# A change to a kernel

A Trainium2 kernel in raw Bass. Each change is traced through the code before it is run; then its result is given, and at the end why.

## The inputs

From the reference program:

~~~python
kernel_name = 'mk_dlrm_tower_d1_rec_r8_a422c8'
~~~

The reference program's inputs, by name, type and shape:

~~~text
r_dense_x: float32 [512, 128]
ids: int32 [512, 26]
tbl_0: float32 [125000, 128]
tbl_1: float32 [12500, 128]
tbl_2: float32 [12500, 128]
tbl_3: float32 [1250, 128]
tbl_4: float32 [1250, 128]
tbl_5: float32 [1000, 128]
tbl_6: float32 [1000, 128]
tbl_7: float32 [12500, 128]
tbl_8: float32 [12500, 128]
tbl_9: float32 [12500, 128]
tbl_10: float32 [12500, 128]
tbl_11: float32 [1000, 128]
tbl_12: float32 [1000, 128]
tbl_13: float32 [12500, 128]
tbl_14: float32 [1250, 128]
tbl_15: float32 [1250, 128]
tbl_16: float32 [1000, 128]
tbl_17: float32 [1000, 128]
tbl_18: float32 [1000, 128]
tbl_19: float32 [1000, 128]
tbl_20: float32 [1250, 128]
tbl_21: float32 [12500, 128]
tbl_22: float32 [1250, 128]
tbl_23: float32 [1250, 128]
tbl_24: float32 [1250, 128]
tbl_25: float32 [1250, 128]
W_top1: float32 [479, 512]
b_top1: float32 [512]
W_top2: float32 [512, 256]
b_top2: float32 [256]
W_top3: float32 [256, 1]
~~~

## The kernel

This version passes the check below.

~~~python
import numpy as np
import concourse.bass as bass
from concourse import mybir
from contextlib import ExitStack
B = 512
D = 128
F = 26
NF = F + 1
PAIRS = NF * (NF - 1) // 2
H1, H2 = 512, 256
P = 128
QP = 32
QUADS = P // QP
PICKED = [5, 6, 11, 12]
GATHERED = [f for f in range(F) if f not in PICKED]
VECTORS = GATHERED + [F] + PICKED
PICKED_ROWS = 1000
PICK_K = 8
PICK_P = PICKED_ROWS // PICK_K
TILE_B = 128
TURNS = B // TILE_B
UNIT_B = 64
UNITS = TILE_B // UNIT_B
FPG = P // UNIT_B
GATHERS = len(GATHERED) // FPG
SLOTS = UNITS * GATHERS
GPT = 4
TPT = -(-GATHERS // GPT)
TILES = UNITS * TPT
ET_BANKS = 3
HX = 1 + len(PICKED)
CLASS_B = UNIT_B // QUADS
GW = 28
JB = GW // QUADS
N1 = H1 // P
N2 = H2 // P
LAST = TURNS - 1
def interaction_kernel(nc, x, ids, base, picked_ids, picked_row, picked_tables, table, w1z, w1x, b1, w2, b2, w3, out):
    fp32 = mybir.dt.float32
    bf16 = mybir.dt.bfloat16
    fp16 = mybir.dt.float16
    i32 = mybir.dt.int32
    ALU = mybir.AluOpType
    ACT = mybir.ActivationFunctionType
    ctx = ExitStack()
    with ctx:
        def sb(name, shape, dt=fp32):
            return ctx.enter_context(nc.sbuf_tensor(name, shape, dt))
        def pb(name, shape):
            return ctx.enter_context(nc.psum_tensor(name, shape, fp32))
        def sem(name):
            return ctx.enter_context(nc.semaphore(name))
        ids_sb = sb("ids_sb", [P, TURNS * SLOTS], i32)
        base_sb = sb("base_sb", [P, GATHERS], i32)
        idx_all = sb("idx_all", [P, (TURNS + 1) * SLOTS], i32)
        idx_now = sb("idx_now", [P, UNITS, GATHERS], i32)
        rows = sb("rows", [P, SLOTS, D])
        pid_i = sb("pid_i", [PICK_P, len(PICKED) * B], i32)
        pid = sb("pid", [PICK_P, len(PICKED) * B], fp16)
        prow = sb("prow", [PICK_P, PICK_K])
        tab = [sb(f"tab{k}", [PICK_P, PICK_K, D]) for k in range(len(PICKED))]
        res = [sb(f"res{k}", [PICK_P, PICK_K, D]) for k in range(2)]
        low = [sb(f"low{k}", [PICK_P, PICK_K, D], bf16) for k in range(2)]
        onehot = [sb(f"onehot{k}", [PICK_P, PICK_K, B], bf16) for k in range(2)]
        x_rows = sb("x_rows", [P, B // P, D])
        hx = sb("hx", [P, HX, B])
        ident = sb("ident", [P, P])
        ct = sb("ct", [P, UNITS, UNIT_B, QP])
        z = sb("z", [P, JB, TILE_B])
        w1z_sb = sb("w1z_sb", [P, JB, H1])
        w1x_sb = sb("w1x_sb", [D, H1])
        w2_sb = sb("w2_sb", [P, N1, H2])
        w3_sb = sb("w3_sb", [P, N2])
        b1_sb = sb("b1_sb", [P, N1])
        b2_sb = sb("b2_sb", [P, N2])
        h1 = sb("h1", [P, N1, TILE_B])
        h2 = sb("h2", [P, N2, TILE_B])
        y_sb = sb("y_sb", [1, TILE_B + B])
        p_et = [pb(f"p_et{k}", [P, 512]) for k in range(ET_BANKS)]
        p_gram = [pb(f"p_gram{u}", [P, CLASS_B, GW]) for u in range(UNITS)]
        p_mlp = [pb(f"p_mlp{k}", [P, 4, TILE_B]) for k in range(3)]
        p_h1 = [p_mlp[n * 2 // N1][:, n % (N1 // 2), :] for n in range(N1)]
        p_h2 = [p_mlp[2][:, 0, :], p_mlp[0][:, 2, :]]
        p_y = p_mlp[2][0:1, 1, :]
        s_ids = sem("s_ids")
        s_pid = sem("s_pid")
        s_tab = [sem(f"s_tab{k}") for k in range(len(PICKED))]
        s_x = sem("s_x")
        s_w = sem("s_w")
        s_idx_all = sem("s_idx_all")
        s_idx = [sem(f"s_idx{u}") for u in range(UNITS)]
        s_units = sem("s_units")
        s_row = [sem(f"s_row{g}") for g in range(SLOTS)]
        s_ident = sem("s_ident")
        s_zero = sem("s_zero")
        s_pid16 = sem("s_pid16")
        s_res = sem("s_res")
        s_low = sem("s_low")
        s_onehot = sem("s_onehot")
        s_picked = sem("s_picked")
        s_xp = sem("s_xp")
        s_hx = sem("s_hx")
        s_et = [sem(f"s_et{t}") for t in range(TILES)]
        s_ct = [sem(f"s_ct{t}") for t in range(TILES)]
        s_cx = [sem(f"s_cx{u}") for u in range(UNITS)]
        s_gram = [sem(f"s_gram{u}") for u in range(UNITS)]
        s_z_dve = [sem(f"s_z_dve{u}") for u in range(UNITS)]
        s_z_act = [sem(f"s_z_act{u}") for u in range(UNITS)]
        s_h1p = [sem(f"s_h1p{k}") for k in range(2)]
        s_h1_dve = sem("s_h1_dve")
        s_h1_act = sem("s_h1_act")
        s_h2p = sem("s_h2p")
        s_h2_dve = sem("s_h2_dve")
        s_h2_act = sem("s_h2_act")
        s_yp = sem("s_yp")
        s_y = sem("s_y")
        s_out = sem("s_out")
        block = ctx.enter_context(nc.Block())
        def done(i):
            return i + 2
        def y_done(m):
            return m + 3
        def gathers_of(t):
            return range(t * GPT, min((t + 1) * GPT, GATHERS))
        def samples_of(m):
            if isinstance(m, int) and m >= LAST:
                return slice((m - LAST) * UNIT_B, (m - LAST + 1) * UNIT_B)
            return slice(0, TILE_B)
        def copy_tiles(engine, copy, mine, i, u):
            engine.wait_ge(s_gram[u], done(i - 1))
            for t in range(TPT):
                tile = u * TPT + t
                if tile % 2 != mine:
                    continue
                engine.wait_ge(s_et[tile], done(i))
                f0, n = t * GPT * FPG, FPG * len(gathers_of(t))
                src = p_et[tile % ET_BANKS][:, 0:n * UNIT_B].rearrange("p (f s) -> p s f", s=UNIT_B)
                copy(ct[:, u, :, f0:f0 + n], src).then_inc(s_ct[tile], 1)
        def copy_z(engine, copy, i, u, classes, finished):
            engine.wait_ge(s_gram[u], done(i))
            engine.wait_ge(s_h1p[0], done(i - 1))
            for s in classes:
                for j in range(QUADS):
                    b0 = u * UNIT_B + s * CLASS_B
                    last = copy(z[QP * j:QP * (j + 1), :, b0:b0 + CLASS_B],
                                p_gram[u][QP * s:QP * (s + 1), :, JB * j:JB * (j + 1)].rearrange("p b g -> p g b"))
            last.then_inc(finished[u], 1)
        @block.sync
        def _(sp):
            sp.dma_start(ids_sb[:], ids).then_inc(s_ids, 16)
            sp.dma_start(pid_i[:], picked_ids.broadcast_to([PICK_P, len(PICKED) * B])).then_inc(s_pid, 16)
            for k in range(0, len(PICKED)):
                sp.dma_start(tab[k][:], picked_tables[k]).then_inc(s_tab[k], 16)
            sp.dma_start(w1z_sb[:], w1z).then_inc(s_w, 16)
            sp.dma_start(w2_sb[:], w2).then_inc(s_w, 16)
            sp.wait_ge(s_y, y_done(LAST + 1))
            sp.dma_start(out, y_sb[:, TILE_B:]).then_inc(s_out, 16)
            sp.wait_ge(s_out, 16)
        @block.gpsimd
        def _(pool):
            nc.gpsimd.memset(ident[:], 0.0).then_inc(s_ident, 1)
            pool.wait_ge(s_ident, 1)
            nc.gpsimd.affine_select(out=ident[:], in_=ident[:], compare_op=ALU.not_equal, fill=1.0, base=0,
                                    pattern=[[-1, P]], channel_multiplier=1).then_inc(s_ident, 1)
            with pool.Fori(0, TURNS) as i:
                for u in range(UNITS):
                    pool.wait_ge(s_idx[u], i + 1)
                    pool.sem_inc(s_units, 1)
                    for g in range(GATHERS):
                        slot = u * GATHERS + g
                        pool.indirect_dma_start(
                            out=rows[:, slot, :], out_offset=None, in_=table,
                            in_offset=bass.IndirectOffsetOnAxis(ap=idx_now[:, u, g:g + 1], axis=0),
                        ).then_inc(s_row[slot], 16)
        @block.vector
        def _(dve):
            nc.vector.memset(idx_all[:, TURNS * SLOTS:], 0).then_inc(s_idx_all, 1)
            dve.wait_ge(s_ids, 32)
            nc.vector.tensor_tensor(
                idx_all[:, 0:TURNS * SLOTS].rearrange("p (v g) -> p v g", g=GATHERS),
                ids_sb[:].rearrange("p (v g) -> p v g", g=GATHERS),
                base_sb[:].rearrange("p (a g) -> p a g", a=1).broadcast_to([P, TURNS * UNITS, GATHERS]),
                ALU.add).then_inc(s_idx_all, 1)
            dve.wait_ge(s_idx_all, 2)
            for u in range(UNITS):
                nc.vector.tensor_copy(idx_now[:, u, :], idx_all[:, u * GATHERS:(u + 1) * GATHERS]).then_inc(s_idx[u], 1)
            for s in [*s_ct[0::2], *s_z_dve, s_y]:
                dve.sem_inc(s, 1)
            nc.vector.memset(h1[:], 0.0).then_inc(s_h1_dve, 1)
            nc.vector.memset(ct[:], 0.0).then_inc(s_zero, 1)
            for k in range(len(PICKED)):
                if k >= 2:
                    dve.wait_ge(s_picked, k - 1)
                dve.wait_ge(s_tab[k], 16)
                top = tab[k][:].bitcast(bf16).rearrange("p k (d h) -> p k d h", h=2)[:, :, :, 1]
                mid = res[k % 2][:].bitcast(bf16).rearrange("p k (d h) -> p k d h", h=2)[:, :, :, 1]
                nc.vector.tensor_tensor(res[k % 2][:], tab[k][:], top, ALU.subtract).then_inc(s_res, 1)
                if k == 0:
                    dve.wait_ge(s_pid16, 1)
                for c in range(PICK_K):
                    nc.vector.tensor_scalar(onehot[k % 2][:, c, :], pid[:, k * B:(k + 1) * B], prow[:, c:c + 1], None,
                                            ALU.is_equal).then_inc(s_onehot, 1)
                    if c == 0:
                        dve.wait_ge(s_res, k + 1)
                        nc.vector.tensor_tensor(low[k % 2][:], res[k % 2][:], mid, ALU.subtract).then_inc(s_low, 1)
            def relu_h1(m):
                c = samples_of(m)
                dve.wait_ge(s_h2p, done(m - 1))
                dve.wait_ge(s_h1p[0], done(m))
                for n in range(N1 // 2):
                    last = nc.vector.tensor_scalar(h1[:, n, c], p_h1[n][:, c], b1_sb[:, n:n + 1], 0.0, ALU.add, ALU.max)
                last.then_inc(s_h1_dve, 1)
            def relu_h2(m):
                c = samples_of(m)
                dve.wait_ge(s_yp, y_done(m - 1))
                dve.wait_ge(s_h2p, done(m))
                nc.vector.tensor_scalar(h2[:, 0, c], p_h2[0][:, c], b2_sb[:, 0:1], 0.0, ALU.add,
                                        ALU.max).then_inc(s_h2_dve, 1)
            def copy_y(m, at, n):
                dve.wait_ge(s_yp, y_done(m))
                nc.vector.tensor_copy(y_sb[0:1, at], p_y[:, samples_of(m)]).then_inc(s_y, 1)
            def unit(i, u, more):
                copy_tiles(dve, nc.vector.tensor_copy, 0, i, u)
                if more:
                    for t in range(TPT):
                        dve.wait_ge(s_et[u * TPT + t], done(i))
                    nc.vector.tensor_copy(idx_now[:, u, :], idx_all[:, bass.ds((i + 1) * SLOTS + u * GATHERS, GATHERS)])\
                        .then_inc(s_idx[u], 1)
                copy_z(dve, nc.vector.tensor_copy, i, u, range(0, QUADS, 2), s_z_dve)
            dve.wait_ge(s_zero, 1)
            dve.wait_ge(s_w, 16 * 6)
            with dve.Fori(0, LAST) as i:
                for u in range(UNITS):
                    unit(i, u, True)
                relu_h2(i - 1)
                relu_h1(i)
                copy_y(i - 1, bass.ds(i * TILE_B, TILE_B), TILE_B)
            unit(LAST, 0, False)
            relu_h2(LAST - 1)
            relu_h1(LAST)
            copy_y(LAST - 1, slice(LAST * TILE_B, TURNS * TILE_B), TILE_B)
            relu_h2(LAST)
            copy_y(LAST, slice(TURNS * TILE_B, TURNS * TILE_B + UNIT_B), UNIT_B)
            unit(LAST, 1, False)
            relu_h1(LAST + 1)
            relu_h2(LAST + 1)
            copy_y(LAST + 1, slice(TURNS * TILE_B + UNIT_B, (TURNS + 1) * TILE_B), UNIT_B)
        @block.scalar
        def _(act):
            act.dma_start(base_sb[:], base).then_inc(s_ids, 16)
            act.dma_start(prow[:], picked_row).then_inc(s_pid, 16)
            act.dma_start(x_rows[:], x).then_inc(s_x, 16)
            act.dma_start(w1x_sb[:], w1x).then_inc(s_w, 16)
            act.dma_start(w3_sb[:], w3).then_inc(s_w, 16)
            act.dma_start(b1_sb[:], b1).then_inc(s_w, 16)
            act.dma_start(b2_sb[:], b2).then_inc(s_w, 16)
            for s in [*s_ct[1::2], *s_cx, *s_z_act, s_h1_act]:
                act.sem_inc(s, 1)
            act.wait_ge(s_pid, 32)
            nc.scalar.copy(pid[:], pid_i[:]).then_inc(s_pid16, 1)
            act.wait_ge(s_xp, 1)
            nc.scalar.copy(hx[:, 0, :], p_mlp[2][:].rearrange("p n b -> p (n b)")).then_inc(s_hx, 1)
            for k in range(len(PICKED)):
                act.wait_ge(s_picked, k + 1)
                nc.scalar.copy(hx[:, 1 + k, :], p_et[k % ET_BANKS][:]).then_inc(s_hx, 1)
            def relu_h1(m):
                c = samples_of(m)
                act.wait_ge(s_h2p, done(m - 1))
                act.wait_ge(s_h1p[1], done(m))
                for n in range(N1 // 2, N1):
                    last = nc.scalar.activation(h1[:, n, c], p_h1[n][:, c], ACT.Relu, bias=b1_sb[:, n:n + 1])
                last.then_inc(s_h1_act, 1)
            def relu_h2(m):
                c = samples_of(m)
                act.wait_ge(s_yp, y_done(m - 1))
                act.wait_ge(s_h2p, done(m))
                nc.scalar.activation(h2[:, 1, c], p_h2[1][:, c], ACT.Relu, bias=b2_sb[:, 1:2]).then_inc(s_h2_act, 1)
            def unit(i, u):
                act.wait_ge(s_gram[u], done(i - 1))
                nc.scalar.copy(ct[:, u, :, len(GATHERED):NF],
                               hx[:, :, bass.ds(i * TILE_B + u * UNIT_B, UNIT_B)].rearrange("p v s -> p s v"))\
                    .then_inc(s_cx[u], 1)
                copy_tiles(act, nc.scalar.copy, 1, i, u)
                copy_z(act, nc.scalar.copy, i, u, range(1, QUADS, 2), s_z_act)
            act.wait_ge(s_zero, 1)
            act.wait_ge(s_hx, HX)
            act.wait_ge(s_w, 16 * 6)
            with act.Fori(0, LAST) as i:
                for u in range(UNITS):
                    unit(i, u)
                relu_h2(i - 1)
                relu_h1(i)
            unit(LAST, 0)
            relu_h2(LAST - 1)
            relu_h1(LAST)
            relu_h2(LAST)
            unit(LAST, 1)
            relu_h1(LAST + 1)
            relu_h2(LAST + 1)
        @block.tensor
        def _(pe):
            for s in [*s_et, *s_gram, *s_h1p, s_yp]:
                pe.sem_inc(s, 1)
            pe.wait_ge(s_ident, 2)
            pe.wait_ge(s_x, 16)
            for t in range(B // P):
                last = nc.tensor.transpose(p_mlp[2][:, t, :], x_rows[:, t, :], ident[:])
            last.then_inc(s_xp, 1)
            for k in range(len(PICKED)):
                if k >= ET_BANKS:
                    pe.wait_ge(s_hx, 2 + k - ET_BANKS)
                top = tab[k][:].bitcast(bf16).rearrange("p k (d h) -> p k d h", h=2)[:, :, :, 1]
                mid = res[k % 2][:].bitcast(bf16).rearrange("p k (d h) -> p k d h", h=2)[:, :, :, 1]
                for c in range(PICK_K):
                    pe.wait_ge(s_onehot, k * PICK_K + c + 1)
                    for n, part in enumerate((top, mid, low[k % 2])):
                        if c == 0 and n == 1:
                            pe.wait_ge(s_res, k + 1)
                        if c == 0 and n == 2:
                            pe.wait_ge(s_low, k + 1)
                        last = nc.tensor.matmul(p_et[k % ET_BANKS][:], part[:, c, :], onehot[k % 2][:, c, :],
                                                start=(c == 0 and n == 0), stop=(c == PICK_K - 1 and n == 2))
                last.then_inc(s_picked, 1)
            def transposes(i, u):
                for t in range(TPT):
                    tile = u * TPT + t
                    before = (tile - ET_BANKS) % TILES
                    pe.wait_ge(s_ct[before], done(i) if before < tile else done(i - 1))
                    for k, g in enumerate(gathers_of(t)):
                        slot = u * GATHERS + g
                        pe.wait_ge(s_row[slot], 16 * (i + 1))
                        last = nc.tensor.transpose(p_et[tile % ET_BANKS][:, k * P:(k + 1) * P], rows[:, slot, :],
                                                   ident[:])
                    last.then_inc(s_et[tile], 1)
            def products(i, u):
                for t in range(TPT):
                    pe.wait_ge(s_ct[u * TPT + t], done(i))
                pe.wait_ge(s_cx[u], done(i))
                pe.wait_ge(s_z_dve[u], done(i - 1))
                pe.wait_ge(s_z_act[u], done(i - 1))
                for b in range(CLASS_B):
                    for s in range(QUADS):
                        v = ct[:, u, s * CLASS_B + b, :]
                        last = nc.tensor.matmul(p_gram[u][QP * s:QP * (s + 1), b, :], v, v[:, 0:GW],
                                                start=True, stop=True)
                last.then_inc(s_gram[u], 1)
            def layer1(m, units, x_at):
                c = samples_of(m)
                turn = LAST if isinstance(m, int) else m
                pe.wait_ge(s_h1_act, done(m - 1))
                for n in [*range(N1 // 2, N1), *range(N1 // 2)]:
                    if n == 0:
                        pe.wait_ge(s_h1_dve, done(m - 1))
                        pe.wait_ge(s_h2_act, done(m - 1))
                    nc.tensor.matmul(p_h1[n][:, c], w1x_sb[:, n * P:(n + 1) * P], hx[:, 0, x_at],
                                     start=True, stop=False)
                    if n == N1 // 2:
                        for u in units:
                            pe.wait_ge(s_z_dve[u], done(turn))
                            pe.wait_ge(s_z_act[u], done(turn))
                    for g in range(JB):
                        last = nc.tensor.matmul(p_h1[n][:, c], w1z_sb[:, g, n * P:(n + 1) * P], z[:, g, c],
                                                start=False, stop=(g == JB - 1))
                    if n == N1 - 1:
                        last.then_inc(s_h1p[1], 1)
                last.then_inc(s_h1p[0], 1)
            def layer2(m):
                c = samples_of(m)
                pe.wait_ge(s_y, y_done(m - 1))
                pe.wait_ge(s_h1_dve, done(m))
                pe.wait_ge(s_h1_act, done(m))
                for n in range(N2):
                    for k in range(N1):
                        last = nc.tensor.matmul(p_h2[n][:, c], w2_sb[:, k, n * P:(n + 1) * P], h1[:, k, c],
                                                start=(k == 0), stop=(k == N1 - 1))
                last.then_inc(s_h2p, 1)
            def layer3(m):
                c = samples_of(m)
                pe.wait_ge(s_h2_dve, done(m))
                pe.wait_ge(s_h2_act, done(m))
                for k in range(N2):
                    last = nc.tensor.matmul(p_y[:, c], w3_sb[:, k:k + 1], h2[:, k, c],
                                            start=(k == 0), stop=(k == N2 - 1))
                last.then_inc(s_yp, 1)
            pe.wait_ge(s_hx, HX)
            pe.wait_ge(s_w, 16 * 6)
            with pe.Fori(0, LAST) as i:
                for u in range(UNITS):
                    transposes(i, u)
                    products(i, u)
                layer2(i - 1)
                layer1(i, range(UNITS), bass.ds(i * TILE_B, TILE_B))
                layer3(i - 1)
            x_at = LAST * TILE_B
            transposes(LAST, 0)
            products(LAST, 0)
            layer2(LAST - 1)
            layer1(LAST, [0], slice(x_at, x_at + UNIT_B))
            layer3(LAST - 1)
            layer2(LAST)
            layer3(LAST)
            transposes(LAST, 1)
            products(LAST, 1)
            layer1(LAST + 1, [1], slice(x_at + UNIT_B, x_at + TILE_B))
            layer2(LAST + 1)
            layer3(LAST + 1)
def kernel(**inputs):
    import concourse.bacc as bacc
    from concourse.bass_utils import run_bass_kernel_spmd
    a = {k: np.asarray(v) for k, v in inputs.items()}
    tables = [a[f"tbl_{f}"] for f in GATHERED]
    starts = np.cumsum([0] + [t.shape[0] for t in tables[:-1]])
    ids = a["ids"][:, GATHERED].reshape(B // UNIT_B, UNIT_B, GATHERS, FPG).transpose(3, 1, 0, 2)
    base = np.repeat(starts.reshape(GATHERS, FPG).T, UNIT_B, axis=0).astype(np.int32)
    low, high = np.triu_indices(NF, k=1)
    pair = np.full((NF, NF), PAIRS)
    pair[low, high] = pair[high, low] = np.arange(PAIRS)
    rows = np.full((QUADS, QP, JB), PAIRS)
    for f in range(NF):
        for g in range(f + 1, NF):
            rows[g // JB, f, g % JB] = pair[VECTORS[f], VECTORS[g]]
    w1 = a["W_top1"]
    padded = np.concatenate([w1[:PAIRS], np.zeros((1, H1), w1.dtype)])
    arrays = {
        "x": a["r_dense_x"].reshape(B // P, P, D).transpose(1, 0, 2),
        "ids": ids.reshape(P, TURNS * SLOTS),
        "base": base,
        "picked_ids": a["ids"][:, PICKED].T.reshape(1, -1),
        "picked_row": np.arange(PICKED_ROWS, dtype=np.float32).reshape(PICK_P, PICK_K),
        "picked_tables": np.stack([a[f"tbl_{f}"].reshape(PICK_P, PICK_K, D) for f in PICKED]),
        "table": np.concatenate(tables),
        "w1z": padded[rows.reshape(P, JB)],
        "w1x": w1[PAIRS:],
        "b1": a["b_top1"].reshape(N1, P).T,
        "w2": a["W_top2"].reshape(N1, P, H2).transpose(1, 0, 2),
        "b2": a["b_top2"].reshape(N2, P).T,
        "w3": a["W_top3"].reshape(N2, P).T,
    }
    arrays = {k: np.ascontiguousarray(v) for k, v in arrays.items()}
    nc = bacc.Bacc("TRN2", target_bir_lowering=False, num_devices=1)
    args = [nc.dram_tensor(k, v.shape, mybir.dt.from_np(v.dtype), kind="ExternalInput").ap() for k, v in arrays.items()]
    out = nc.dram_tensor("y", (1, B), mybir.dt.float32, kind="ExternalOutput").ap()
    interaction_kernel(nc, *args, out)
    r = run_bass_kernel_spmd(nc, [arrays], core_ids=[0])
    return r.results[0]["y"].reshape(B, 1)
~~~

## The check

Each version is built for the chip and then run in the instruction-level simulator with its race detector on. The run must end, and the outputs must be finite and agree with the reference within bounds. A version can fail by a data race, a semaphore race, a deadlock, NaN or inf, wrong values, a read of memory that it has not written, or a refusal by the build. The simulator fills memory that was never written with NaN and refuses most reads of bytes that still belong to an earlier tile. The race detector takes semaphore waits and drains, with what follows from them, as order. Queue order serves between TensorE's matmuls and transposes, except in the row-tile case below; on another engine it does not order a compute instruction's write after an earlier compute instruction's read, whatever the distance. It also counts as data races, when nothing orders them, two engines on one PSUM bank and 32-partition quadrant, reads included; two matmuls from different row tiles of one tiling mode into one bank and quadrant; and two Pool instructions in which different Q7 cores both read or both write the same 16 partitions, the cores being counted from each operand's start partition. A wait on an engine's compute instruction covers its earlier compute instructions. Most reads of SBUF or PSUM bytes last written under another tensor's name are refused, padding included.

## Change 1, to the kernel above

~~~diff
--- before.py
+++ after.py
@@ -27,8 +27,8 @@
 GPT = 4
 TPT = -(-GATHERS // GPT)
 TILES = UNITS * TPT
-ET_BANKS = 3
-HX = 1 + len(PICKED)
+ET_BANKS = 2
+HALF = len(PICKED) // 2
 CLASS_B = UNIT_B // QUADS
 GW = 28
 JB = GW // QUADS
@@ -55,15 +55,16 @@
         idx_all = sb("idx_all", [P, (TURNS + 1) * SLOTS], i32)
         idx_now = sb("idx_now", [P, UNITS, GATHERS], i32)
         rows = sb("rows", [P, SLOTS, D])
-        pid_i = sb("pid_i", [PICK_P, len(PICKED) * B], i32)
-        pid = sb("pid", [PICK_P, len(PICKED) * B], fp16)
+        pid_i = sb("pid_i", [PICK_P, TURNS, len(PICKED) * TILE_B], i32)
+        pid = sb("pid", [PICK_P, TURNS + 1, len(PICKED) * TILE_B], fp16)
         prow = sb("prow", [PICK_P, PICK_K])
         tab = [sb(f"tab{k}", [PICK_P, PICK_K, D]) for k in range(len(PICKED))]
-        res = [sb(f"res{k}", [PICK_P, PICK_K, D]) for k in range(2)]
-        low = [sb(f"low{k}", [PICK_P, PICK_K, D], bf16) for k in range(2)]
-        onehot = [sb(f"onehot{k}", [PICK_P, PICK_K, B], bf16) for k in range(2)]
+        res = [sb(f"res{k}", [PICK_P, PICK_K, D]) for k in range(len(PICKED))]
+        low = [sb(f"low{k}", [PICK_P, PICK_K, D], bf16) for k in range(len(PICKED))]
+        onehot = [sb(f"onehot{k}", [PICK_P, PICK_K, TILE_B], bf16) for k in range(len(PICKED))]
+        picked = sb("picked", [P, len(PICKED), TILE_B])
         x_rows = sb("x_rows", [P, B // P, D])
-        hx = sb("hx", [P, HX, B])
+        xt = sb("xt", [P, B])
         ident = sb("ident", [P, P])
         ct = sb("ct", [P, UNITS, UNIT_B, QP])
         z = sb("z", [P, JB, TILE_B])
@@ -75,15 +76,17 @@
         b2_sb = sb("b2_sb", [P, N2])
         h1 = sb("h1", [P, N1, TILE_B])
         h2 = sb("h2", [P, N2, TILE_B])
-        y_sb = sb("y_sb", [1, TILE_B + B])
+        y_sb = sb("y_sb", [1, B])
         p_et = [pb(f"p_et{k}", [P, 512]) for k in range(ET_BANKS)]
         p_gram = [pb(f"p_gram{u}", [P, CLASS_B, GW]) for u in range(UNITS)]
+        p_pick = pb("p_pick", [P, len(PICKED), TILE_B])
         p_mlp = [pb(f"p_mlp{k}", [P, 4, TILE_B]) for k in range(3)]
         p_h1 = [p_mlp[n * 2 // N1][:, n % (N1 // 2), :] for n in range(N1)]
         p_h2 = [p_mlp[2][:, 0, :], p_mlp[0][:, 2, :]]
         p_y = p_mlp[2][0:1, 1, :]
         s_ids = sem("s_ids")
-        s_pid = sem("s_pid")
+        s_prow = sem("s_prow")
+        s_pid = [sem(f"s_pid{t}") for t in range(TURNS)]
         s_tab = [sem(f"s_tab{k}") for k in range(len(PICKED))]
         s_x = sem("s_x")
         s_w = sem("s_w")
@@ -94,12 +97,13 @@
         s_ident = sem("s_ident")
         s_zero = sem("s_zero")
         s_pid16 = sem("s_pid16")
-        s_res = sem("s_res")
-        s_low = sem("s_low")
-        s_onehot = sem("s_onehot")
-        s_picked = sem("s_picked")
+        s_res = [sem(f"s_res{k}") for k in range(len(PICKED))]
+        s_low = [sem(f"s_low{k}") for k in range(len(PICKED))]
         s_xp = sem("s_xp")
-        s_hx = sem("s_hx")
+        s_xt = sem("s_xt")
+        s_onehot = [sem(f"s_onehot{k}") for k in range(len(PICKED))]
+        s_picked = [sem(f"s_picked{k}") for k in range(len(PICKED))]
+        s_stage = [sem(f"s_stage{h}") for h in range(2)]
         s_et = [sem(f"s_et{t}") for t in range(TILES)]
         s_ct = [sem(f"s_ct{t}") for t in range(TILES)]
         s_cx = [sem(f"s_cx{u}") for u in range(UNITS)]
@@ -118,14 +122,16 @@
         block = ctx.enter_context(nc.Block())
         def done(i):
             return i + 2
-        def y_done(m):
-            return m + 3
         def gathers_of(t):
             return range(t * GPT, min((t + 1) * GPT, GATHERS))
         def samples_of(m):
             if isinstance(m, int) and m >= LAST:
                 return slice((m - LAST) * UNIT_B, (m - LAST + 1) * UNIT_B)
             return slice(0, TILE_B)
+        def top_half(t):
+            return t[:].bitcast(bf16).rearrange("p k (d h) -> p k d h", h=2)[:, :, :, 1]
+        def one_turn(t, i):
+            return t[:, i, :] if isinstance(i, int) else t[:, bass.ds(i, 1), :].rearrange("p a n -> p (a n)")
         def copy_tiles(engine, copy, mine, i, u):
             engine.wait_ge(s_gram[u], done(i - 1))
             for t in range(TPT):
@@ -148,13 +154,21 @@
         @block.sync
         def _(sp):
             sp.dma_start(ids_sb[:], ids).then_inc(s_ids, 16)
-            sp.dma_start(pid_i[:], picked_ids.broadcast_to([PICK_P, len(PICKED) * B])).then_inc(s_pid, 16)
-            for k in range(0, len(PICKED)):
+            for k in range(len(PICKED)):
                 sp.dma_start(tab[k][:], picked_tables[k]).then_inc(s_tab[k], 16)
+                if k == 0:
+                    sp.dma_start(x_rows[:], x).then_inc(s_x, 16)
+            for t in range(1, TURNS):
+                sp.dma_start(pid_i[:, t, :], picked_ids[t:t + 1, :].broadcast_to([PICK_P, len(PICKED) * TILE_B]))\
+                    .then_inc(s_pid[t], 16)
+            sp.dma_start(w1x_sb[:], w1x).then_inc(s_w, 16)
             sp.dma_start(w1z_sb[:], w1z).then_inc(s_w, 16)
             sp.dma_start(w2_sb[:], w2).then_inc(s_w, 16)
-            sp.wait_ge(s_y, y_done(LAST + 1))
-            sp.dma_start(out, y_sb[:, TILE_B:]).then_inc(s_out, 16)
+            sp.dma_start(w3_sb[:], w3).then_inc(s_w, 16)
+            sp.dma_start(b1_sb[:], b1).then_inc(s_w, 16)
+            sp.dma_start(b2_sb[:], b2).then_inc(s_w, 16)
+            sp.wait_ge(s_y, done(LAST + 1))
+            sp.dma_start(out, y_sb[:]).then_inc(s_out, 16)
             sp.wait_ge(s_out, 16)
         @block.gpsimd
         def _(pool):
@@ -184,25 +198,25 @@
             dve.wait_ge(s_idx_all, 2)
             for u in range(UNITS):
                 nc.vector.tensor_copy(idx_now[:, u, :], idx_all[:, u * GATHERS:(u + 1) * GATHERS]).then_inc(s_idx[u], 1)
-            for s in [*s_ct[0::2], *s_z_dve, s_y]:
+            nc.vector.memset(ct[:, :, :, NF:QP], 0.0).then_inc(s_zero, 1)
+            nc.vector.memset(pid[:, TURNS, :], 0.0).then_inc(s_zero, 1)
+            for s in [*s_ct[0::2], *s_z_dve, s_y, s_h1_dve, s_h2_dve]:
                 dve.sem_inc(s, 1)
-            nc.vector.memset(h1[:], 0.0).then_inc(s_h1_dve, 1)
-            nc.vector.memset(ct[:], 0.0).then_inc(s_zero, 1)
+            def one_hot(i, tables):
+                for k in tables:
+                    now = slice(k * TILE_B, (k + 1) * TILE_B)
+                    for c in range(PICK_K):
+                        last = nc.vector.tensor_scalar(onehot[k][:, c, :], one_turn(pid, i)[:, now], prow[:, c:c + 1],
+                                                       None, ALU.is_equal)
+                    last.then_inc(s_onehot[k], 1)
+            dve.wait_ge(s_prow, 16)
+            dve.wait_ge(s_pid16, 1)
             for k in range(len(PICKED)):
-                if k >= 2:
-                    dve.wait_ge(s_picked, k - 1)
+                one_hot(0, [k])
                 dve.wait_ge(s_tab[k], 16)
-                top = tab[k][:].bitcast(bf16).rearrange("p k (d h) -> p k d h", h=2)[:, :, :, 1]
-                mid = res[k % 2][:].bitcast(bf16).rearrange("p k (d h) -> p k d h", h=2)[:, :, :, 1]
-                nc.vector.tensor_tensor(res[k % 2][:], tab[k][:], top, ALU.subtract).then_inc(s_res, 1)
-                if k == 0:
-                    dve.wait_ge(s_pid16, 1)
-                for c in range(PICK_K):
-                    nc.vector.tensor_scalar(onehot[k % 2][:, c, :], pid[:, k * B:(k + 1) * B], prow[:, c:c + 1], None,
-                                            ALU.is_equal).then_inc(s_onehot, 1)
-                    if c == 0:
-                        dve.wait_ge(s_res, k + 1)
-                        nc.vector.tensor_tensor(low[k % 2][:], res[k % 2][:], mid, ALU.subtract).then_inc(s_low, 1)
+                nc.vector.tensor_tensor(res[k][:], tab[k][:], top_half(tab[k]), ALU.subtract).then_inc(s_res[k], 1)
+                dve.wait_ge(s_res[k], 1)
+                nc.vector.tensor_tensor(low[k][:], res[k][:], top_half(res[k]), ALU.subtract).then_inc(s_low[k], 1)
             def relu_h1(m):
                 c = samples_of(m)
                 dve.wait_ge(s_h2p, done(m - 1))
@@ -212,57 +226,76 @@
                 last.then_inc(s_h1_dve, 1)
             def relu_h2(m):
                 c = samples_of(m)
-                dve.wait_ge(s_yp, y_done(m - 1))
+                dve.wait_ge(s_yp, done(m - 1))
                 dve.wait_ge(s_h2p, done(m))
                 nc.vector.tensor_scalar(h2[:, 0, c], p_h2[0][:, c], b2_sb[:, 0:1], 0.0, ALU.add,
                                         ALU.max).then_inc(s_h2_dve, 1)
-            def copy_y(m, at, n):
-                dve.wait_ge(s_yp, y_done(m))
+            def copy_y(m, at):
+                dve.wait_ge(s_yp, done(m))
                 nc.vector.tensor_copy(y_sb[0:1, at], p_y[:, samples_of(m)]).then_inc(s_y, 1)
-            def unit(i, u, more):
+            def tiles(i, u, more=True):
                 copy_tiles(dve, nc.vector.tensor_copy, 0, i, u)
                 if more:
                     for t in range(TPT):
                         dve.wait_ge(s_et[u * TPT + t], done(i))
                     nc.vector.tensor_copy(idx_now[:, u, :], idx_all[:, bass.ds((i + 1) * SLOTS + u * GATHERS, GATHERS)])\
                         .then_inc(s_idx[u], 1)
+            def products(i, u):
                 copy_z(dve, nc.vector.tensor_copy, i, u, range(0, QUADS, 2), s_z_dve)
-            dve.wait_ge(s_zero, 1)
+            def next_one_hot(i, tables):
+                for k in tables:
+                    dve.wait_ge(s_picked[k], i)
+                    one_hot(i, [k])
+            dve.wait_ge(s_zero, 2)
+            tiles(0, 0)
+            dve.wait_ge(s_pid16, TURNS)
+            next_one_hot(1, range(len(PICKED)))
             dve.wait_ge(s_w, 16 * 6)
             with dve.Fori(0, LAST) as i:
-                for u in range(UNITS):
-                    unit(i, u, True)
-                relu_h2(i - 1)
+                products(i, 0)
+                tiles(i, 1)
+                products(i, 1)
+                next_one_hot(i + 2, range(HALF))
                 relu_h1(i)
-                copy_y(i - 1, bass.ds(i * TILE_B, TILE_B), TILE_B)
-            unit(LAST, 0, False)
-            relu_h2(LAST - 1)
+                next_one_hot(i + 2, range(HALF, len(PICKED)))
+                relu_h2(i)
+                tiles(i + 1, 0)
+                copy_y(i, bass.ds(i * TILE_B, TILE_B))
+            products(LAST, 0)
             relu_h1(LAST)
-            copy_y(LAST - 1, slice(LAST * TILE_B, TURNS * TILE_B), TILE_B)
             relu_h2(LAST)
-            copy_y(LAST, slice(TURNS * TILE_B, TURNS * TILE_B + UNIT_B), UNIT_B)
-            unit(LAST, 1, False)
+            copy_y(LAST, slice(LAST * TILE_B, LAST * TILE_B + UNIT_B))
+            tiles(LAST, 1, more=False)
+            products(LAST, 1)
             relu_h1(LAST + 1)
             relu_h2(LAST + 1)
-            copy_y(LAST + 1, slice(TURNS * TILE_B + UNIT_B, (TURNS + 1) * TILE_B), UNIT_B)
+            copy_y(LAST + 1, slice(LAST * TILE_B + UNIT_B, TURNS * TILE_B))
         @block.scalar
         def _(act):
             act.dma_start(base_sb[:], base).then_inc(s_ids, 16)
-            act.dma_start(prow[:], picked_row).then_inc(s_pid, 16)
-            act.dma_start(x_rows[:], x).then_inc(s_x, 16)
-            act.dma_start(w1x_sb[:], w1x).then_inc(s_w, 16)
-            act.dma_start(w3_sb[:], w3).then_inc(s_w, 16)
-            act.dma_start(b1_sb[:], b1).then_inc(s_w, 16)
-            act.dma_start(b2_sb[:], b2).then_inc(s_w, 16)
-            for s in [*s_ct[1::2], *s_cx, *s_z_act, s_h1_act]:
+            act.dma_start(pid_i[:, 0, :], picked_ids[0:1, :].broadcast_to([PICK_P, len(PICKED) * TILE_B]))\
+                .then_inc(s_pid[0], 16)
+            act.dma_start(prow[:], picked_row).then_inc(s_prow, 16)
+            for s in [*s_ct[1::2], *s_cx, *s_z_act, s_h1_act, s_h2_act]:
                 act.sem_inc(s, 1)
-            act.wait_ge(s_pid, 32)
-            nc.scalar.copy(pid[:], pid_i[:]).then_inc(s_pid16, 1)
-            act.wait_ge(s_xp, 1)
-            nc.scalar.copy(hx[:, 0, :], p_mlp[2][:].rearrange("p n b -> p (n b)")).then_inc(s_hx, 1)
-            for k in range(len(PICKED)):
-                act.wait_ge(s_picked, k + 1)
-                nc.scalar.copy(hx[:, 1 + k, :], p_et[k % ET_BANKS][:]).then_inc(s_hx, 1)
+            def narrow_ids(i):
+                act.wait_ge(s_pid[i], 16)
+                nc.scalar.copy(pid[:, i, :], pid_i[:, i, :]).then_inc(s_pid16, 1)
+            def stage(i, h):
+                ks = slice(h * HALF, (h + 1) * HALF)
+                for k in range(h * HALF, (h + 1) * HALF):
+                    act.wait_ge(s_picked[k], i + 1)
+                for u in range(UNITS):
+                    act.wait_ge(s_cx[u], done(i - 1))
+                nc.scalar.copy(picked[:, ks, :], p_pick[:, ks, :]).then_inc(s_stage[h], 1)
+            def columns(i, u):
+                act.wait_ge(s_gram[u], done(i - 1))
+                for h in range(2):
+                    act.wait_ge(s_stage[h], i + 1)
+                nc.scalar.copy(ct[:, u, :, len(GATHERED)], xt[:, bass.ds(i * TILE_B + u * UNIT_B, UNIT_B)])
+                nc.scalar.copy(ct[:, u, :, len(GATHERED) + 1:NF],
+                               picked[:, :, u * UNIT_B:(u + 1) * UNIT_B].rearrange("p v s -> p s v"))\
+                    .then_inc(s_cx[u], 1)
             def relu_h1(m):
                 c = samples_of(m)
                 act.wait_ge(s_h2p, done(m - 1))
@@ -272,55 +305,62 @@
                 last.then_inc(s_h1_act, 1)
             def relu_h2(m):
                 c = samples_of(m)
-                act.wait_ge(s_yp, y_done(m - 1))
+                act.wait_ge(s_yp, done(m - 1))
                 act.wait_ge(s_h2p, done(m))
                 nc.scalar.activation(h2[:, 1, c], p_h2[1][:, c], ACT.Relu, bias=b2_sb[:, 1:2]).then_inc(s_h2_act, 1)
-            def unit(i, u):
-                act.wait_ge(s_gram[u], done(i - 1))
-                nc.scalar.copy(ct[:, u, :, len(GATHERED):NF],
-                               hx[:, :, bass.ds(i * TILE_B + u * UNIT_B, UNIT_B)].rearrange("p v s -> p s v"))\
-                    .then_inc(s_cx[u], 1)
+            def tiles(i, u):
                 copy_tiles(act, nc.scalar.copy, 1, i, u)
+            def products(i, u):
                 copy_z(act, nc.scalar.copy, i, u, range(1, QUADS, 2), s_z_act)
-            act.wait_ge(s_zero, 1)
-            act.wait_ge(s_hx, HX)
+            narrow_ids(0)
+            act.wait_ge(s_xp, 1)
+            nc.scalar.copy(xt[:], p_mlp[2][:].rearrange("p n b -> p (n b)")).then_inc(s_xt, 1)
+            act.wait_ge(s_zero, 2)
+            act.wait_ge(s_xt, 1)
+            stage(0, 0)
+            stage(0, 1)
+            for t in range(1, TURNS):
+                narrow_ids(t)
+            for u in range(UNITS):
+                columns(0, u)
+            tiles(0, 0)
             act.wait_ge(s_w, 16 * 6)
             with act.Fori(0, LAST) as i:
+                products(i, 0)
+                stage(i + 1, 0)
+                tiles(i, 1)
+                products(i, 1)
+                stage(i + 1, 1)
                 for u in range(UNITS):
-                    unit(i, u)
-                relu_h2(i - 1)
+                    columns(i + 1, u)
                 relu_h1(i)
-            unit(LAST, 0)
-            relu_h2(LAST - 1)
+                relu_h2(i)
+                tiles(i + 1, 0)
+            products(LAST, 0)
             relu_h1(LAST)
             relu_h2(LAST)
-            unit(LAST, 1)
+            tiles(LAST, 1)
+            products(LAST, 1)
             relu_h1(LAST + 1)
             relu_h2(LAST + 1)
         @block.tensor
         def _(pe):
-            for s in [*s_et, *s_gram, *s_h1p, s_yp]:
+            for s in [*s_et, *s_gram, *s_h1p, s_h2p, s_yp]:
                 pe.sem_inc(s, 1)
-            pe.wait_ge(s_ident, 2)
-            pe.wait_ge(s_x, 16)
-            for t in range(B // P):
-                last = nc.tensor.transpose(p_mlp[2][:, t, :], x_rows[:, t, :], ident[:])
-            last.then_inc(s_xp, 1)
-            for k in range(len(PICKED)):
-                if k >= ET_BANKS:
-                    pe.wait_ge(s_hx, 2 + k - ET_BANKS)
-                top = tab[k][:].bitcast(bf16).rearrange("p k (d h) -> p k d h", h=2)[:, :, :, 1]
-                mid = res[k % 2][:].bitcast(bf16).rearrange("p k (d h) -> p k d h", h=2)[:, :, :, 1]
-                for c in range(PICK_K):
-                    pe.wait_ge(s_onehot, k * PICK_K + c + 1)
-                    for n, part in enumerate((top, mid, low[k % 2])):
-                        if c == 0 and n == 1:
-                            pe.wait_ge(s_res, k + 1)
-                        if c == 0 and n == 2:
-                            pe.wait_ge(s_low, k + 1)
-                        last = nc.tensor.matmul(p_et[k % ET_BANKS][:], part[:, c, :], onehot[k % 2][:, c, :],
-                                                start=(c == 0 and n == 0), stop=(c == PICK_K - 1 and n == 2))
-                last.then_inc(s_picked, 1)
+            def pick(i, tables):
+                for k in tables:
+                    if k >= HALF:
+                        pe.wait_ge(s_stage[0], i + 1)
+                    elif not isinstance(i, int):
+                        pe.wait_ge(s_stage[1], i)
+                    pe.wait_ge(s_onehot[k], i + 1)
+                    for n, part in enumerate((top_half(tab[k]), top_half(res[k]), low[k])):
+                        if isinstance(i, int):
+                            pe.wait_ge((s_tab[k], s_res[k], s_low[k])[n], (16, 1, 1)[n])
+                        for c in range(PICK_K):
+                            last = nc.tensor.matmul(p_pick[:, k, :], part[:, c, :], onehot[k][:, c, :],
+                                                    start=(n == 0 and c == 0), stop=(n == 2 and c == PICK_K - 1))
+                    last.then_inc(s_picked[k], 1)
             def transposes(i, u):
                 for t in range(TPT):
                     tile = u * TPT + t
@@ -352,7 +392,7 @@
                     if n == 0:
                         pe.wait_ge(s_h1_dve, done(m - 1))
                         pe.wait_ge(s_h2_act, done(m - 1))
-                    nc.tensor.matmul(p_h1[n][:, c], w1x_sb[:, n * P:(n + 1) * P], hx[:, 0, x_at],
+                    nc.tensor.matmul(p_h1[n][:, c], w1x_sb[:, n * P:(n + 1) * P], xt[:, x_at],
                                      start=True, stop=False)
                     if n == N1 // 2:
                         for u in units:
@@ -366,7 +406,7 @@
                 last.then_inc(s_h1p[0], 1)
             def layer2(m):
                 c = samples_of(m)
-                pe.wait_ge(s_y, y_done(m - 1))
+                pe.wait_ge(s_y, done(m - 1))
                 pe.wait_ge(s_h1_dve, done(m))
                 pe.wait_ge(s_h1_act, done(m))
                 for n in range(N2):
@@ -382,21 +422,28 @@
                     last = nc.tensor.matmul(p_y[:, c], w3_sb[:, k:k + 1], h2[:, k, c],
                                             start=(k == 0), stop=(k == N2 - 1))
                 last.then_inc(s_yp, 1)
-            pe.wait_ge(s_hx, HX)
+            pe.wait_ge(s_ident, 2)
+            pe.wait_ge(s_x, 16)
+            for t in range(B // P):
+                last = nc.tensor.transpose(p_mlp[2][:, t, :], x_rows[:, t, :], ident[:])
+            last.then_inc(s_xp, 1)
+            pick(0, range(len(PICKED)))
+            transposes(0, 0)
+            pe.wait_ge(s_xt, 1)
             pe.wait_ge(s_w, 16 * 6)
             with pe.Fori(0, LAST) as i:
-                for u in range(UNITS):
-                    transposes(i, u)
-                    products(i, u)
-                layer2(i - 1)
+                products(i, 0)
+                pick(i + 1, range(HALF))
+                transposes(i, 1)
+                products(i, 1)
+                pick(i + 1, range(HALF, len(PICKED)))
                 layer1(i, range(UNITS), bass.ds(i * TILE_B, TILE_B))
-                layer3(i - 1)
+                layer2(i)
+                transposes(i + 1, 0)
+                layer3(i)
             x_at = LAST * TILE_B
-            transposes(LAST, 0)
             products(LAST, 0)
-            layer2(LAST - 1)
             layer1(LAST, [0], slice(x_at, x_at + UNIT_B))
-            layer3(LAST - 1)
             layer2(LAST)
             layer3(LAST)
             transposes(LAST, 1)
@@ -425,7 +472,7 @@
         "x": a["r_dense_x"].reshape(B // P, P, D).transpose(1, 0, 2),
         "ids": ids.reshape(P, TURNS * SLOTS),
         "base": base,
-        "picked_ids": a["ids"][:, PICKED].T.reshape(1, -1),
+        "picked_ids": a["ids"][:, PICKED].reshape(TURNS, TILE_B, len(PICKED)).transpose(0, 2, 1).reshape(TURNS, -1),
         "picked_row": np.arange(PICKED_ROWS, dtype=np.float32).reshape(PICK_P, PICK_K),
         "picked_tables": np.stack([a[f"tbl_{f}"].reshape(PICK_P, PICK_K, D) for f in PICKED]),
         "table": np.concatenate(tables),
~~~

### Trace

1. The hunks in order.
 - Constants: `ET_BANKS` 3→2, `HX` replaced by `HALF` = 2.
 - SBUF: `pid_i`, `pid` split by turn; four `res`, `low`, `onehot`; new `picked`; `xt` for `hx`; shorter `y_sb`.
 - PSUM: new `p_pick`.
 - Semaphores: per-turn `s_pid`, `s_prow`, per-table `s_res`, `s_low`, `s_onehot`, `s_picked`, plus `s_stage`, `s_xt`.
 - Helpers: `y_done` gone; `top_half`, `one_turn` added.
 - SP: all six weight loads, x and ids of turns 1-3.
 - DVE: narrower `ct` memset, `pid` padding memset, no `h1` memset, one-hots per turn, new loop order.
 - ACT: `narrow_ids`, `stage`, `columns`, new order.
 - PE: `pick` inside the loop, layers of turn i in trip i.
 - Host: `picked_ids` becomes [4, 512].

2. Space. PSUM: 2 + 2 + 1 + 3 = 8 banks; `p_pick` is 4·128·4 = 2048 bytes, one bank, and `p_gram` is 16·28·4 = 1792. It fits exactly. SBUF: the largest are `tab` and `res` at 16 KiB each, `ct` 16, `w1z_sb` 14, `rows` 11, `pid_i`, `low` and `onehot` 8 each; the whole is near 130 KiB against about 208. Semaphores number about 91 of the 256 on the core, of which some are reserved.

3. Are the ids laid out as read? The host gives, per turn, four tables × 128 samples; `now = slice(k * TILE_B, ...)` reads table k. `columns` takes samples `u * UNIT_B` of `picked` and `i * TILE_B + u * UNIT_B` of `xt`, the same samples as gather unit u. `ct` column 22 is x and 23-26 the picked tables, matching `VECTORS`.

4. Is all of `ct` written now that only 27:32 is cleared? Tiles give columns 0-7, 8-15, 16-21; `columns` gives 22 and 23-26; the memset gives 27-31. DVE passes `wait_ge(s_zero, 2)` before its first tile copy, so the PE wait on `s_ct` at 2 covers the memset.

5. `h1` and `h2` lose their dummy trip. `layer2(-1)` and `layer3(-1)` are gone, so the first read of `h1` is `layer2(0)` after `s_h1_dve`, `s_h1_act` ≥ 2. Each has one `sem_inc` and then `relu_h1(0)`: 2. `s_h2p`, `s_h2_dve`, `s_h2_act`, `s_yp`, `s_y` likewise start at 1 = `done(-1)`. The SP wait is `done(4)` = 6; `s_y` gets 1 + copies for m = 0..4 = 6.

6. Loads. `s_w` receives six DMAs, all on SP, waited at 96. `s_pid[t]` has one DMA each, so no partial counts mix. `s_ids` has two, waited at 32. `s_x` and `s_prow` are waited at 16 by PE and DVE before use.

7. The `p_et` banks with two slots. Bank = tile % 2, predecessor (tile−2)%6. Tile 0 waits `s_ct[4]` ≥ i+1, tile 1 `s_ct[5]` ≥ i+1, tile 2 `s_ct[0]` ≥ i+2, tiles 3-5 wait 1-3 at i+2. Each bank's only previous tile is read before the overwrite. Bank 0 is read by DVE only, bank 1 by ACT only.

8. Can PE write `p_pick` while ACT reads its bank? `pick(0, ...)`: tables 0, 1 run, then k = 2 waits `s_stage[0]` ≥ 1. `stage(0, 0)` waits for `s_picked[0]` and `[1]` ≥ 1, so it reads while PE is held off the bank. `stage(0, 1)` reads after `s_picked[2]`, `[3]`; the next writer, `pick(1, [0, 1])`, waits `s_stage[1]` ≥ 1. Middle trip i = 1: `pick(2, ...)` waits `s_stage[1]` ≥ 2, then `s_stage[0]` ≥ 3; counts match `stage(1,1)` and `stage(2,0)`. Last trip i = 2: 3 and 4. The groups run one after another, so a `start` that clears the bank's bits only touches finished groups, whose data stays, as the Trainium skill's PSUM page states.

9. `picked` is rewritten by ACT after ACT read it; queue order alone would not serve. `stage(i+1, 0)` waits both `s_cx[u]` ≥ i+2, reached when `columns(i, u)` completes (1 initially, 2 after turn 0). `columns` in turn waits both `s_stage[h]` ≥ i+1 for its data and `s_gram[u]` ≥ `done(i-1)` before overwriting `ct`. The first copy in `columns` has no increment, but the second follows it on ACT and covers it. `xt` is guarded by ACT's `wait_ge(s_xt, 1)`.

10. One-hots. `one_hot(0)` waits `s_pid16` ≥ 1. `next_one_hot(1)` waits `s_pid16` ≥ 4 and `s_picked[k]` ≥ 1. In trip i, turn i+2 waits `s_picked[k]` ≥ i+2, which `pick(i+1)` supplies, so PE is done reading. At i = 2 it reads `pid[:, 4, :]`, the memset padding, in bounds of five; `s_picked` reaches 4. PE's `pick(i+1)` needs `s_onehot[k]` ≥ i+2, made a trip earlier. DVE's `low` waits `s_res[k]`; PE waits `s_tab`, `s_res`, `s_low` in turn 0.

11. Prologue deadlock? `pick(0)` needs `stage(0,0)`, which needs `s_xp` and `s_zero`, both early. DVE makes all turn-0 one-hots without waiting for PE. DVE then enters `tiles(0, 0)`, needing `s_et[0..2]`. PE reaches them after `pick(0)`; tile 2 needs DVE's copy of tile 0, which precedes. ACT's `narrow_ids(1..3)` waits only on DMAs, so DVE's wait for 4 ends; `stage(0,1)` does not depend on it.

12. Loop deadlock, trip i. PE: products 0, pick 0-1, transposes 1, products 1, pick 2-3, layer1, layer2, transposes of next unit 0, layer3. ACT reaches `stage(i+1,0)` with pick 0-1 already issued, then copies tile 3, which tile 5 needs. DVE meets tile 4 right after its z copy. ACT `stage(i+1,1)` needs pick 2-3, which needs only stage 0 and old one-hots. `relu_h1` follows layer1 and precedes layer2. `tiles(i+1,0)` on both engines comes after `relu_h2(i)`, whose layer2 PE has already issued; tile 2's wait on tile 0 closes. DVE's `copy_y(i)` comes last, after layer3, and `layer2(i+1)` is the one that waits for it. No cycle.

13. MLP banks. `p_mlp[0]`: DVE reads `p_h1[0,1]` before layer2 writes `p_h2[1]` (`s_h1_dve`); ACT's read of `p_h2[1]` precedes the next n = 0 (`s_h2_act` ≥ `done(m-1)`). `p_mlp[1]`: `s_h1_act`. `p_mlp[2]`: `xt` copy by `s_xt`; layer3 after `s_h2_dve`; layer2 after `s_y`. `h1` reuse waits `s_h2p`, `h2` reuse `s_yp`.

14. Gather indices. `tiles(i+1, 0)` at i = 2 reads `idx_all` columns 88-98 of 110, zeroed, and raises `s_idx[0]` once beyond what Pool uses; harmless. `idx_now` and `rows` are reused after `s_et` for all three tiles, which implies `s_row`.

15. Tail. PE: products(3,0), layers for m = 3, transposes(3,1), products(3,1), layers for m = 4. DVE and ACT follow the same order. `s_cx[1]` is 5 = `done(3)` from `columns(3,1)` in trip 2. `y_sb` slices 384:448 and 448:512 finish the 512 outputs.

16. Operands. `one_turn` with a register merges a size-1 dim with a contiguous 512, then slices it; nothing illegal for DVE. `pid` is fp16 with an fp32 scalar as before, and ids up to 999 are exact.

17. No fault was found. The riskiest new access is ACT's read of `p_pick` beside PE's matmuls in the same bank, closed by the `s_stage[0]` and `s_stage[1]` waits in `pick`. The forecast is a pass.

Verdict before the run: it passes the check (chance of passing: 90 in 100).

### Result

The version passed the check.

## Why change 1 passed

A near version failed with a data race:

~~~text
PsumBankConflict: PSUM bank conflict (core 0): PE WRITE(p_pick) and the earlier Activation READ(p_pick) both use PSUM bank 4, partitions 0-31, and nothing orders them: the earlier instruction is Activation instruction #9 and engine PE is only synchronized with Activation instructions through #4.
Prior Instruction I-481 : ACT TensorCopy wait:S[s_cx1]>=1 out=[dt.float32@picked_set:[[512, 128], [1, 256]]] in=[dt.float32@p_pick_set:[[512, 128], [1, 256]]]  update:S[s_stage0]++1
[cut]
~~~

From that version to this one:

~~~diff
--- before.py
+++ after.py
@@ -316,10 +316,10 @@
             act.wait_ge(s_xp, 1)
             nc.scalar.copy(xt[:], p_mlp[2][:].rearrange("p n b -> p (n b)")).then_inc(s_xt, 1)
-            for t in range(1, TURNS):
-                narrow_ids(t)
             act.wait_ge(s_zero, 2)
             act.wait_ge(s_xt, 1)
             stage(0, 0)
             stage(0, 1)
+            for t in range(1, TURNS):
+                narrow_ids(t)
             for u in range(UNITS):
                 columns(0, u)
@@ -350,6 +350,8 @@
             def pick(i, tables):
                 for k in tables:
-                    if not isinstance(i, int):
-                        pe.wait_ge(s_stage[k // HALF], i)
+                    if k >= HALF:
+                        pe.wait_ge(s_stage[0], i + 1)
+                    elif not isinstance(i, int):
+                        pe.wait_ge(s_stage[1], i)
                     pe.wait_ge(s_onehot[k], i + 1)
                     for n, part in enumerate((top_half(tab[k]), top_half(res[k]), low[k])):
~~~

The likeliest break was `p_pick`. Its four tables fill one 2 KiB bank: PE writes tables 0 and 1, then 2 and 3, while ACT empties each pair with `stage`. Columns are disjoint, but the check and the Trainium skill's PSUM page both count by bank and 32-partition quadrant, reads included.

In the near version `pick` waited for `s_stage[k // HALF]` only when `i` was not an int, and only for `i`. `pick(0, ...)` therefore had no stage wait. Once `s_picked[1]` rose, `stage(0, 0)` could read tables 0 and 1 while PE began table 2. The message fits: I-481 reads 256 `p_pick` columns on all partitions, updates `s_stage0`, is Activation #9, and PE is synchronized only through #4. The message does not print the PE instruction; table 2 of turn 0 is likely. In the loop the old wait for `k >= HALF` also missed `stage(i+1, 0)`, but there PE's waits in `products(i, 1)` on `s_ct[3]` and `s_ct[5]`, raised by ACT's later tile copies, cover that read.

Now `pe.wait_ge(s_stage[0], i + 1)` orders the first-half read before tables 2 and 3 are written. `pe.wait_ge(s_stage[1], i)` orders the second-half read before the next turn's tables 0 and 1. `stage` reads a half only after both its `s_picked` waits, so neither engine enters the bank while the other uses it.

On a chip. No chip run of this version is shown, and a pass in the simulator leaves that open.

The trace in hindsight. The forecast was right, for the cause the near run confirms. Step 8 decided it, with the stage counts 1 in turn 0, then 2 and 3 for `pick(2, ...)`, then 3 and 4 for `pick(3, ...)`; these recount correctly.

Step 2 is false in one figure: "the whole is near 130 KiB". The tensors add up to about 124 KiB per partition, still far under 208. Its eight PSUM banks and 91 semaphores are right.

The pass settles the doubts of steps 11 and 12 about deadlock, and step 16's about the `one_turn` operand being accepted by the build. No step rested on left-out lines.

To carry over. When a change lets PE fill one part of a PSUM bank while another engine empties another part, check from the first turn on that every PE write waits for the previous read of that bank and quadrant, however disjoint the columns.
